# A change to a kernel

A Trainium2 kernel in Tile for eight cores. Each change is traced through the code before it is run; then its result is given, and at the end why.

## The inputs

From the reference program:

~~~python
kernel_name = 'mk_decoder_postln_d1_seqx_r8_d3d1ed'
~~~

The reference program's inputs, by name, type and shape, before any split over the cores:

~~~text
x: bfloat16 [64, 64, 256]
ctx_2048: bfloat16 [64, 64, 256]
L0_attn_qkv_w: bfloat16 [768, 256]
L0_attn_qkv_b: bfloat16 [768]
L0_attn_out_w: bfloat16 [256, 256]
L0_attn_out_b: bfloat16 [256]
L0_attn_alibi_slopes: bfloat16 [16]
L0_xattn_Wh: bfloat16 [2, 128, 128]
L0_xattn_wg_w: bfloat16 [256, 256]
L0_xattn_wo_w: bfloat16 [256, 256]
L0_xattn_gn_gamma: bfloat16 [256]
L0_xattn_gn_beta: bfloat16 [256]
L0_ffn_gate_w: bfloat16 [64, 256]
L0_ffn_experts_w1: bfloat16 [64, 176, 256]
L0_ffn_experts_w2: bfloat16 [64, 256, 176]
L0_ffn_shared_gate_up: bfloat16 [704, 256]
L0_ffn_shared_down: bfloat16 [256, 352]
~~~

## The kernel

This version passes the check below. Parts that the changes do not touch are left out, as marked.

~~~python
import contextlib
import functools
import math
import ml_dtypes
import numpy as np
import concourse.bass as bass
import concourse.tile as tile
from concourse import mybir
from concourse.libnrt import ArmIdentity, get_dma_mask_from_physical
AXES = ("core_a", "core_b", "hbm")
BF = mybir.dt.bfloat16
F32 = mybir.dt.float32
ALU = mybir.AluOpType
ACT = mybir.ActivationFunctionType
AX = mybir.AxisListType
NEG = -1.0e9
def input_shard_spec():
    return {
        "x": (AXES, None, None),
        "ctx_2048": (AXES, None, None),
        "L0_ffn_experts_w1": (AXES, None, None),
        "L0_ffn_experts_w2": (AXES, None, None),
    }
def _tables():
# ... lines 25 to 33 left out
    on = np.zeros((128, 2, 32))
# ... lines 35 to 45 left out
    t2["later"] = np.tile(np.where((p[:, None] >= 64) & (idx_[None, :] < p[:, None] - 64), 1.0, 0.0), (1, 2))
    t2["wq"] = np.where((p[:, None] - 32) // 8 == 0, 1.0, np.tile(-idx_[None, :], (128, 2)))
# ... lines 48 to 56 left out
    D = np.where(expo[None] <= 0, gam[:, None, None] ** expo[None], 0.0)
    D = D / np.sqrt(D.sum(-1))[:, None, :] / math.sqrt(128.0)
# ... lines 59 to 70 left out
def kernel(tc, ins, outs):
    nc = tc.nc
    out = outs[0]
    GROUPS = [list(range(8))]
    tabs = _tables()
    dram = [nc.inline_tensor(tb, name="tbl%d" % i) for i, (tb, _) in enumerate(tabs)]
    with contextlib.ExitStack() as outer:
        cp = outer.enter_context(tc.sbuf_pool(name="const", bufs=1))
        wp = outer.enter_context(tc.sbuf_pool(name="work", bufs=2))
        early = contextlib.ExitStack()
        ep = early.enter_context(tc.sbuf_pool(name="early", bufs=1))
        early_ps = contextlib.ExitStack()
        pp = early_ps.enter_context(tc.psum_pool(name="ps", bufs=1))
        taken = iter([7, 6, 0, 1, 2, 3, 0, 1, 4, 5, 6, 7,
                      0, 1, 2, 3, 4, 5, 6, 7, 0, 1, 4, 5, 2, 3, 2, 4, 5, 6, 7, 3,
                      2, 3, 0, 1, 6, 4, 5, 2, 3, 2, 6, 7, 0, 1, 2, 3,
                      4, 5, 0, 1, 2, 3, 0, 6, 7, 1, 2, 4, 5])
        def ps(dt=F32):
            return pp.tile([128, 512 if dt == F32 else 1024], dt, name="ps", tag="b%d" % next(taken))
        def pw(dt=F32):
            return [ps(dt), ps(dt)]
        nc.scalar.preload_act_table_set("natural_log_exp_and_others")
        wall = cp.tile([128, 8, 5888], BF, name="wall")
        sall = cp.tile([128, 8, 64], F32, name="sall")
        x_sb = ep.tile([128, 4, 256], BF, name="x_sb", tag="g7")
        nc.sync.dma_start(out=x_sb[:], in_=ins["x"][:, :, :].rearrange("b (s t) d -> (b s) t d", t=4))
        Ts = [(cp if i in (0, 2, 3) else ep).tile([128, tb.shape[1]], BF if i < 3 else F32, name="T%d" % i) for i, (tb, _) in enumerate(tabs)]
        TO = {n: (i, a, b) for i, (_, o) in enumerate(tabs) for n, (a, b) in o.items()}
        def tb_(n):
            i, a, b = TO[n]
            return Ts[i][:, a:b]
        nc.scalar.dma_start(out=Ts[0][:], in_=dram[0][:, :])
        wqkv = ep.tile([128, 6, 256], BF, name="wqkv", tag="g12")
        nc.sync.dma_start(out=wqkv[:], in_=ins["L0_attn_qkv_w"][:, :].rearrange("(c p) h -> p c h", p=128))
        slop = ep.tile([128, 16], BF, name="slop")
        nc.scalar.dma_start(out=slop[:], in_=ins["L0_attn_alibi_slopes"][:].rearrange("(o n) -> o n", o=1).broadcast_to([128, 16]))
        rows = ep.tile([6, 128], BF, name="rows")
        nc.scalar.dma_start(out=rows[:], in_=ins["L0_attn_qkv_b"][:].rearrange("(m p) -> m p", p=128))
        nc.sync.dma_start(out=Ts[3][:], in_=dram[3][:, :])
        sl24 = ep.tile([56, 2], BF, name="sl24")
        nc.scalar.dma_start(out=sl24[32:56, :], in_=ins["L0_attn_alibi_slopes"][:].rearrange("(g n r) -> g n r", g=1, r=2).broadcast_to([3, 8, 2]))
        nc.sync.dma_start(out=Ts[1][:], in_=dram[1][:, :])
        RmX = ep.tile([128, 2, 128], BF, name="RmX")
        i1, a1, b1 = TO["later"]
        for hf in range(2):
            nc.sync.dma_start(out=RmX[:, hf, :], in_=dram[1][:, a1:b1])
        orow = ep.tile([1, 256], BF, name="orow")
        nc.sync.dma_start(out=orow[:], in_=ins["L0_attn_out_b"][:].rearrange("(o n) -> o n", o=1))
        outw = ep.tile([128, 2, 256], BF, name="outw")
        nc.sync.dma_start(out=outw[:], in_=ins["L0_attn_out_w"][:, :].rearrange("(c p) h -> p c h", p=128))
        gate = ep.tile([64, 256], BF, name="gate")
        nc.sync.dma_start(out=gate[:], in_=ins["L0_ffn_gate_w"][:, :])
        ctx_sb = ep.tile([128, 4, 256], BF, name="ctx_sb")
        nc.sync.dma_start(out=ctx_sb[:], in_=ins["ctx_2048"][:, :, :].rearrange("(t b) s d -> (b s) t d", b=2))
        wh = ep.tile([128, 2, 128], BF, name="wh")
        nc.sync.dma_start(out=wh[:], in_=ins["L0_xattn_Wh"][:, :, :].rearrange("h d e -> d h e"))
        w1a = ep.tile([128, 8, 256], BF, name="w1a", tag="g4")
        w1b = ep.tile([96, 4, 256], BF, name="w1b")
        w1d = ins["L0_ffn_experts_w1"]
        nc.sync.dma_start(out=w1a[:], in_=w1d[:, 0:128, :].rearrange("a i h -> i a h"))
        for e2 in range(2):
            nc.scalar.dma_start(out=w1b[48 * e2:48 * e2 + 48], in_=w1d[e2::2, 128:176, :].rearrange("a i h -> i a h"))
        w2n = cp.tile([128, 2, 8, 176], BF, name="w2n", tag="g6")
        for c in range(2):
            nc.sync.dma_start(out=w2n[:, c, :, :], in_=ins["L0_ffn_experts_w2"][:, c * 128:(c + 1) * 128, :].rearrange("a p i -> p a i"))
        wg = ep.tile([128, 2, 256], BF, name="wg")
        nc.sync.dma_start(out=wg[:], in_=ins["L0_xattn_wg_w"][:, :].rearrange("(c p) h -> p c h", p=128))
        wo = ep.tile([128, 2, 256], BF, name="wo")
        nc.sync.dma_start(out=wo[:], in_=ins["L0_xattn_wo_w"][:, :].rearrange("(c p) h -> p c h", p=128))
        gnb = ep.tile([128, 2, 256], BF, name="gnb")
        nc.sync.dma_start(out=gnb[:, 0, :], in_=ins["L0_xattn_gn_gamma"][:].rearrange("(o n) -> o n", o=1).broadcast_to([128, 256]))
        nc.sync.dma_start(out=gnb[:, 1, :], in_=ins["L0_xattn_gn_beta"][:].rearrange("(o n) -> o n", o=1).broadcast_to([128, 256]))
        sgu = cp.tile([128, 2, 3, 256], BF, name="sgu")
# ... lines 144 to 147 left out
        sdn = cp.tile([128, 2, 352], BF, name="sdn")
# ... lines 149 to 151 left out
        ones = cp.tile([1, 128], BF, name="ones")
        nc.vector.memset(ones[:], 1.0)
        onec = cp.tile([128, 1], BF, name="onec")
        nc.vector.memset(onec[:], 1.0)
        vP = ep.tile([128, 4, 8, 64], BF, name="vP", tag="g5")
        nc.gpsimd.memset(vP[:], 0.0)
        eps = cp.tile([128, 2], F32, name="eps")
        nc.gpsimd.memset(eps[:, 0:1], 1e-5)
        nc.gpsimd.memset(eps[:, 1:2], 1e-3)
        mhalf = cp.tile([128, 1], F32, name="mhalf")
        nc.gpsimd.memset(mhalf[:], -0.5)
        ev = [0]
        latest = {}
        def evac(out_ap, in_ap, eng=None):
            ev[0] += 1
            e = eng or ("v" if ev[0] % 2 else "s")
            latest[e] = nc.vector.tensor_copy(out_ap, in_ap) if e == "v" else nc.scalar.copy(out_ap, in_ap)
        def trans(dst, s):
            np_ = s.shape[0]
            nc.tensor.transpose(dst, s, ident[0:np_, 0:np_])
        order = contextlib.ExitStack()
        order.enter_context(tc.manual_schedule(engines={mybir.EngineType.PE}))
        warm = ep.tile([128, 512], BF, name="warm", tag="g2")
# ... lines 175 to 178 left out
        def keep_clock(dst, n, src):
            for _ in range(n):
                nc.tensor.matmul(dst, lhsT=ident, rhs=src, start=True, stop=True, skip_group_check=True)
        xT = ep.tile([128, 2, 512], BF, name="xT", tag="g8")
# ... lines 183 to 187 left out
        wqT = ep.tile([128, 2, 6, 128], BF, name="wqT", tag="g14")
# ... lines 189 to 199 left out
        bcol = ep.tile([128, 6], F32, name="bcol")
        nc.vector.tensor_copy(bcol[:], t[:, 0:6])
        bvc = ep.tile([128, 2], BF, name="bvc")
        nc.vector.tensor_copy(bvc[:], t[:, 4:6])
        qbs = ep.tile([128, 2, 2], F32, name="qbs")
        nc.vector.tensor_tensor(qbs[:], bcol[:, 0:2].unsqueeze(2).to_broadcast([128, 2, 2]),
                                tb_("par").unsqueeze(1).to_broadcast([128, 2, 2]), ALU.mult)
        qE = ep.tile([128, 2, 8, 2, 64], BF, name="qE", tag="g3")
        kT = ep.tile([128, 2, 512], BF, name="kT", tag="g11")
# ... lines 209 to 227 left out
        wmine = cp.tile([128, 5888], BF, name="wmine", tag="g0")
        wm1 = wmine[:, 0:2816].rearrange("p (m n) -> p m n", m=4)
        wm2 = wmine[:, 2816:5888].rearrange("p (m n) -> p m n", m=4)
        nc.gpsimd.memset(wm2[:, :, 512:768], 0.0)
        def weights1(g, e_, one):
            m2 = slice(2 * g, 2 * g + 2)
            for hc in range(2):
                t = one(BF)
                for a in range(4):
                    trans(t[:, a * 128:(a + 1) * 128], w1a[:, 4 * g + a, hc * 128:(hc + 1) * 128])
                for m in range(2):
                    trans(t[:, 512 + m * 96:608 + m * 96], w1b[:, 2 * g + m, hc * 128:(hc + 1) * 128])
                evac(wm1[:, m2, hc * 352:hc * 352 + 256], t[:, 0:512].rearrange("p (m n) -> p m n", m=2), e_[hc])
                evac(wm1[:, m2, hc * 352 + 256:hc * 352 + 352], t[:, 512:704].rearrange("p (m n) -> p m n", m=2), e_[hc])
                yield
        def send_w(sem, *cols, after=None):
            for lo, hi in cols:
                cc.remote_dma_broadcast_einops(wall[:, :, lo:hi], wmine[:, lo:hi], remote_sem=cc.sems[sem], repeat="R p f -> S p R f")
                if after is not None:
                    tc.add_manual_dep(cc.last_trigger.ins, after.ins.name, mybir.DependencyInfo(mybir.DependencyClass.Sync, mybir.DependencyReason.DATA), reason="rank loads first")
            cc.wait_inc(cc.sems[sem], 16 * len(cols), acquire=[wall[:, :, lo:hi] for lo, hi in cols])
        def weights2(g, e_, one):
            m2 = slice(2 * g, 2 * g + 2)
            t0, t1 = one(BF), one(BF)
            for a in range(4):
                for c in range(2):
                    trans(t0[:, (a * 2 + c) * 128:(a * 2 + c + 1) * 128], w2n[:, c, 4 * g + a, 0:128])
            for m in range(2):
                for c in range(2):
                    for e2 in range(2):
                        nc.tensor.transpose(t1[64 * e2:64 * e2 + 48, m * 256 + c * 128:m * 256 + (c + 1) * 128], w2n[:, c, 4 * g + 2 * m + e2, 128:176],
                                            ident, tile_position=(0, 64 * e2))
            yield
            for m in range(2):
                evac(wm2[:, 2 * g + m, 0:512], t0[:, m * 512:(m + 1) * 512], e_[0])
            for e2 in range(2):
                P = slice(64 * e2, 64 * e2 + 48)
                evac(wm2[P, m2, 512:768], t1[P, 0:512].rearrange("p (m n) -> p m n", m=2), e_[1])
            yield
        biasS = ep.tile([128, 4, 2, 64], BF, name="biasS")
        tmpS = ep.tile([128, 4, 2, 64], F32, name="tmpS", tag="g13")
        slv = slop[:].rearrange("p (c j r) -> p j c r", c=2, j=4)
        with tc.high_priority(), tc.issue_after(latest["wq"].ins):
            for pr, eng in ((0, nc.vector), (1, nc.gpsimd)):
                P = slice(64 * pr, 64 * pr + 64)
# ... lines 273 to 275 left out
        P = slice(32, 56)
        v32 = ep.tile([56, 2, 64], F32, name="v32")
        lo32 = ep.tile([56, 2, 64], F32, name="lo32")
        hi = ep.tile([56, 2, 64], BF, name="hi")
# ... lines 280 to 284 left out
        for hf in range(2):
            nc.gpsimd.tensor_tensor(RmX[P, hf, :].rearrange("p (r q) -> p r q", r=2), v32[P], lo32[P], ALU.add)
        mneg = ep.tile([128, 2, 4, 2, 4], BF, name="mneg")
        def scores(bh, jjs, banks_):
            tv = {jj: bk.rearrange("p (c b k) -> p c b k", c=2, b=4) for jj, bk in zip(jjs, banks_)}
            for jj in jjs:
                nc.tensor.matmul(tv[jj], lhsT=ident, rhs=biasS[:, jj, :, :].unsqueeze(2).to_broadcast([128, 2, 4, 64]), start=True, stop=False, skip_group_check=True)
            yield
            for c in range(2):
                for b4 in range(4):
                    b = bh * 4 + b4
                    for jj in jjs:
                        rp = slice(32 * jj, 32 * jj + 32)
                        nc.tensor.matmul(tv[jj][:, c, b4, :], lhsT=qE[rp, c, b].rearrange("p r q -> p (r q)"), rhs=kT[rp, c, b * 64:(b + 1) * 64],
                                         start=False, stop=True, skip_group_check=True, tile_position=(32 * jj, 0))
            for jj in jjs:
                nc.vector.tensor_reduce(mneg[:, bh, jj], tv[jj], axis=AX.X, op=ALU.max, negate=True)
            yield
        PT = ep.tile([128, 4, 2, 2, 2, 2, 64], BF, name="PT", tag="g2")
        selm = tb_("selm").rearrange("p (j c b n) -> p j c b n", j=4, c=2, b=2)
        def scores_t(hf):
            tt_ = [ps() for jj in range(4)]
            for c in range(2):
                for b2 in range(2):
                    for bp in range(2):
                        b = hf * 4 + b2 * 2 + bp
                        for jj in range(4):
                            rp = slice(32 * jj, 32 * jj + 32)
                            o = tt_[jj][64 * bp:64 * bp + 64, (c * 2 + b2) * 128:(c * 2 + b2 + 1) * 128]
                            nc.tensor.matmul(o, lhsT=kT[rp, c, b * 64:(b + 1) * 64], rhs=qE[rp, c, b].rearrange("p r q -> p (r q)"),
                                             start=c == 0 and b2 == 0, stop=False, skip_group_check=True, tile_position=(32 * jj, 64 * bp))
            return tt_
        def row_max(hf):
            mt = ps(BF)
            nc.tensor.transpose(mt[0:32, 0:128], mneg[:, hf].rearrange("p j c b -> p (j c b)"), ident)
            with tc.high_priority():
                evac(RmX[0:32, hf, :], mt[0:32, 0:128], "s")
        def soft(hf, tt_, jjs=range(4)):
            for jj in jjs:
                for c in range(2):
                    for b2 in range(2):
                        nc.tensor.matmul(tt_[jj][:, (c * 2 + b2) * 128:(c * 2 + b2 + 1) * 128], lhsT=selm[:, jj, c, b2, :], rhs=RmX[:, hf, :], start=False, stop=True, skip_group_check=True)
                nc.scalar.activation(PT[:, jj, hf].rearrange("p c b r q -> p (c b r q)"), tt_[jj][:], ACT.Exp)
        y = cp.tile([128, 4, 256], BF, name="y")
        cctx = tc.collective(replica_groups=GROUPS, shared_outs=[wall[:], sall[:]], sems=5)
        cc = cctx.__enter__()
        sc0 = scores(0, range(4), [ps()[:] for jj in range(4)])
        next(sc0)
        next(sc0)
        wqv = wqT[:].rearrange("p c m n -> p c (m n)")
        t = pw()
        for tt in range(4):
# ... lines 337 to 339 left out
        vv = vP[:].rearrange("p (a b) j (r e d) -> p a b j r e d", a=2, r=2, e=2)
# ... lines 341 to 344 left out
        oT = ep.tile([128, 2, 8, 64], BF, name="oT", tag="g10")
        onesP = tb_("onesP").rearrange("p (r n) -> p r n", r=2)
        def pv_half(hf, banks_):
            db = [bk[:, 0:256] for bk in banks_]
            ob = [bk[:, 256:512] for bk in banks_]
            for par_ in range(2):
                for jj in range(4):
                    for bp in range(2):
                        P = slice(64 * bp, 64 * bp + 64)
                        nc.tensor.matmul(db[bp][32 * jj:32 * jj + 32].rearrange("p (f q) -> p f q", f=4),
                                         lhsT=onesP[P, par_, :],
                                         rhs=PT[P, jj, hf, :, :, par_, :].rearrange("p c b q -> p (c b) q"),
                                         start=par_ == 0, stop=False, skip_group_check=True, tile_position=(64 * bp, 32 * jj))
            for c in range(2):
                for b2 in range(2):
                    for par_ in range(2):
                        for jj in range(4):
                            for bp in range(2):
                                P = slice(64 * bp, 64 * bp + 64)
                                nc.tensor.matmul(ob[bp][32 * jj:32 * jj + 32, (c * 2 + b2) * 64:(c * 2 + b2 + 1) * 64],
                                                 lhsT=vP[P, hf * 2 + b2, c * 4 + jj, par_ * 32:par_ * 32 + 32],
                                                 rhs=PT[P, jj, hf, c, b2, par_, :],
                                                 start=c == 0 and b2 == 0 and par_ == 0, stop=False, skip_group_check=True, tile_position=(64 * bp, 32 * jj))
            for bp in range(2):
                rc = wp.tile([128, 256], F32, name="rc")
                nc.scalar.activation(rc[:], db[bp], ACT.Ln)
                nc.scalar.activation(rc[:], rc[:], ACT.Exp, scale=-1.0)
                nc.vector.tensor_tensor(oT[:, :, bass.ds(hf * 4 + bp, 2, 2), :], ob[bp].rearrange("p (c b q) -> p c b q", c=2, b=2),
                                        rc[:].rearrange("p (c b q) -> p c b q", c=2, b=2), ALU.mult)
        st0 = scores_t(0)
        sc1 = scores(1, [0, 1], [w[:] for w in pw()])
        next(sc1)
        next(sc1)
        row_max(0)
        sc2 = scores(1, [2, 3], [w[:] for w in pw()])
        next(sc2)
        next(sc2)
        soft(0, st0)
        st1 = scores_t(1)
        row_max(1)
        soft(1, st1)
        cT = ep.tile([128, 2, 512], BF, name="cT", tag="g12")
        whT = ep.tile([128, 2, 128], BF, name="whT")
        for c in range(2):
            t = ps(BF)
            for tt in range(4):
                trans(t[:, tt * 128:(tt + 1) * 128], ctx_sb[:, tt, c * 128:(c + 1) * 128])
            trans(t[:, 512:640], wh[:, c, :])
            evac(cT[:, c], t[:, 0:512], "v")
            evac(whT[:, c], t[:, 512:640], "v")
        pv_half(0, pw())
        w1 = weights1(0, "vv", ps)
        next(w1)
        pv_half(1, pw())
        owT = ep.tile([128, 2, 256], BF, name="owT")
        gT = cp.tile([128, 2, 64], BF, name="gT")
        t = ps(BF)
        for c in range(2):
            for m in range(2):
                trans(t[:, (c * 2 + m) * 128:(c * 2 + m + 1) * 128], outw[:, m, c * 128:(c + 1) * 128])
        for hc in range(2):
            trans(t[:, 512 + hc * 64:576 + hc * 64], gate[:, hc * 128:(hc + 1) * 128])
        nc.vector.tensor_copy(owT[:].rearrange("p c n -> p (c n)"), t[:, 0:512])
        nc.vector.tensor_copy(gT[:].rearrange("p c (m r e) -> p c m r e", m=4, r=8), t[:, 512:640].rearrange("p (c r m e) -> p c m r e", c=2, r=8, m=4))
        next(w1)
        send_w(0, (0, 1408))
        t = ps()
        for c in range(2):
            nc.tensor.matmul(t[0:1, 0:256], lhsT=bvc[:, c:c + 1], rhs=owT[:, c, :], start=c == 0, stop=False, skip_group_check=True)
        nc.tensor.matmul(t[0:1, 0:256], lhsT=ones[:, 0:1], rhs=orow[:], start=False, stop=True, skip_group_check=True)
        brow = ep.tile([1, 256], BF, name="brow")
        nc.vector.tensor_copy(brow[:], t[0:1, 0:256])
        zb = [ps(), ps()]
# ... lines 418 to 421 left out
        K1 = ep.tile([128, 2, 512], BF, name="K1", tag="g14")
        for h in range(2):
            t = ps()
            nc.tensor.matmul(t[:], lhsT=wh[:, h, :], rhs=cT[:, h], start=True, stop=True)
            evac(K1[:, h], t[:], "s")
        oTf = oT[:].rearrange("p c b q -> p c (b q)")
        def half_stats(pieces, e, nm):
            n = len(pieces)
            mv = wp.tile([128, n, 2], F32, name="mv" + nm)
            for i in range(n):
                st = wp.tile([128, 6], F32, name="st")
                nc.vector.bn_stats(st[:], pieces[i])
                nc.vector.bn_aggr(mv[:, i, :], st[:])
            r = wp.tile([128, n], F32, name="rstd" + nm)
            nc.scalar.activation(r[:], mv[:, :, 1], ACT.Ln, bias=eps[:, e:e + 1])
            nc.scalar.activation(r[:], r[:], ACT.Exp, scale=-0.5)
            return mv, r
        def normalize(dst, srcs, mv, r, engs, nm):
            if "s" in engs:
                m = wp.tile([128, 2], F32, name="nmr" + nm)
                nc.vector.scalar_tensor_tensor(m[:], mv[:, :, 0], -1.0, r[:], ALU.mult, ALU.mult)
            for i in range(2):
                if engs[i] == "v":
                    nc.vector.tensor_scalar(dst[i], srcs[i], mv[:, i, 0:1], r[:, i:i + 1], ALU.subtract, ALU.mult)
                else:
                    latest["n"] = nc.scalar.activation(dst[i], srcs[i], ACT.Identity, bias=m[:, i:i + 1], scale=r[:, i:i + 1])
# ... lines 448 to 450 left out
        K2 = ep.tile([128, 2, 512], BF, name="K2", tag="g3")
        t_k2 = pw()
        for h in range(2):
            nc.tensor.matmul(t_k2[h][:], lhsT=whT[:, h, :], rhs=K1[:, h], start=True, stop=True)
        for h in range(2):
            evac(K2[:, h], t_k2[h][:], "s")
        w2 = weights2(0, "ss", ps)
        next(w2)
        keep_clock(t_k2[0][:], 3, cT[:, 0])
        x1b = ep.tile([128, 4, 256], BF, name="x1b")
# ... lines 461 to 466 left out
        x1T = ep.tile([128, 2, 4, 2, 64], BF, name="x1T", tag="g9")
        tx = [ps(BF), ps(BF)]
        for tt in range(2):
# ... lines 470 to 478 left out
        smine = ep.tile([128, 64], F32, name="smine")
# ... lines 480 to 488 left out
        w_sent = cc.last_trigger.ins
        cc.wait_inc(cc.sems[4], 16, acquire=[sall[:]], block_collective=True)
        Wga = ep.tile([128, 4, 256], BF, name="Wga", tag="g5")
        Wgm = ep.tile([128, 4, 256], BF, name="Wgm", tag="g3")
        Wbt = ep.tile([128, 4, 256], BF, name="Wbt", tag="g14")
# ... lines 494 to 501 left out
        V = ep.tile([128, 2, 512], BF, name="V", tag="g13")
# ... lines 503 to 507 left out
        for bh in range(2):
            evac(V[:, bh], t[bh][:], "vs"[bh])
        with tc.issue_after(w_sent):
            nc.gpsimd.tensor_tensor(Wbt[:], Wga[:], gnb[:, 1, :].unsqueeze(1).to_broadcast([128, 4, 256]), ALU.mult)
        for _ in weights1(1, "ss", ps):
            pass
        send_w(2, (1408, 2816))
        w2 = weights2(1, "ss", ps)
        next(w2)
        next(w2)
        early_ps.close()
        pa = outer.enter_context(tc.psum_pool(name="pa", bufs=1, reuse_waits="tile"))
        pr = outer.enter_context(tc.psum_pool(name="pr", bufs=4, reuse_waits="tile"))
        mid = contextlib.ExitStack()
        pc = mid.enter_context(tc.psum_pool(name="pc", bufs=1, reuse_waits="tile"))
        banks, turn = [pr] * 4, [0]
        def rot(dt=F32):
            turn[0] += 1
            pool = banks[turn[0] % len(banks)]
            return pool.tile([128, 512 if dt == F32 else 1024], dt, name="rot", tag="rot")
        ssum = ep.tile([128, 64], F32, name="ssum")
# ... lines 529 to 531 left out
        AT = ep.tile([128, 64], BF, name="AT")
        sneg = ep.tile([128, 64], F32, name="sneg")
# ... lines 534 to 536 left out
        ob = pc.tile([128, 2, 2, 2, 128], F32, name="ob")
        for g in range(2):
            for bh in range(2):
                for h in range(2):
                    P = slice(64 * h, 64 * h + 64)
                    nc.tensor.matmul(ob[64 * bh:64 * bh + 64, h, g], lhsT=AT[P, :], rhs=V[P, bh, g * 256:(g + 1) * 256], start=g == 0, stop=True, skip_group_check=True, tile_position=(64 * h, 64 * bh))
        sguT = cp.tile([128, 2, 2, 352], BF, name="sguT")
        sdT = cp.tile([128, 3, 256], BF, name="sdT")
        tsg = []
        def shared_w1(*hcs):
            for hc in hcs:
                t = rot(BF)
                for g in range(2):
                    for k in range(3):
                        n = 128 if k < 2 else 96
                        trans(t[:, g * 352 + k * 128:g * 352 + k * 128 + n], sgu[0:n, g, k, hc * 128:(hc + 1) * 128])
                tsg.append(t)
        def shared_w2():
            t = rot(BF)
            tv = t[:, 0:768].rearrange("p (k h) -> p k h", k=3)
            for k in range(3):
                n = 128 if k < 2 else 96
                for c in range(2):
                    trans(tv[0:n, k, c * 128:(c + 1) * 128], sdn[:, c, k * 128:k * 128 + n])
            nc.scalar.copy(sdT[:, 0:2], tv[:, 0:2])
            nc.scalar.copy(sdT[0:96, 2], tv[0:96, 2])
        G = ep.tile([128, 4, 256], BF, name="G", tag="g11")
        dg = ep.tile([128, 4, 128], BF, name="dg", tag="Rm")
# ... lines 565 to 569 left out
        GT = ep.tile([128, 2, 2, 4, 64], BF, name="GT", tag="g8")
        GTf = GT[:].rearrange("p c h b s -> p c (h b s)")
        x2b = cp.tile([128, 4, 256], BF, name="x2b")
        x2T = cp.tile([128, 2, 2, 2, 128], BF, name="x2T")
        zt = [pa.tile([128, 256], F32, name="z", tag="acc%d" % i) for i in range(2)]
        zs = [z[:] for z in zt]
        keep_clock(zs[0], 5, cT[:, 0, 0:256])
        mid.close()
        pr2 = outer.enter_context(tc.psum_pool(name="pr2", bufs=2, reuse_waits="tile"))
        gts = []
        for c in range(2):
# ... lines 581 to 593 left out
        for i in range(2):
            zt.append(pr2.tile([128, 512], F32, name="rot", tag="rot"))
            zs.append(zt[-1][:, 0:256])
            nc.tensor.matmul(zs[2 + i], lhsT=ident, rhs=x1b[:, 2 + i, :], start=True, stop=False, skip_group_check=True)
        def z_out(t):
            for c in range(2):
                nc.tensor.matmul(zs[t], lhsT=GTf[:, c, t::4], rhs=wo[:, c, :], start=False, stop=c == 1, skip_group_check=True)
# ... lines 601 to 611 left out
        comb = cp.tile([128, 4, 64], BF, name="comb")
        mk = cp.tile([128, 4, 64], BF, name="mk")
        rk = cp.tile([128, 4, 64], BF, name="rk")
        cmax = cp.tile([1, 2, 32], F32, name="cmax")
        dp = outer.enter_context(tc.tile_pool(name="scratch", bufs=1, space=bass.MemoryType.DRAM))
        rts = [dp.tile([128, 2, 128], BF, name="rt%d" % g) for g in range(2)]
        lts, nms, m8s, ees, sms, rtb = {}, {}, {}, {}, {}, {}
        def x2_t(g):
            t = rot(BF)
            for c in range(2):
                for i in range(2):
                    trans(t[:, (c * 2 + i) * 128:(c * 2 + i + 1) * 128], x2b[:, 2 * g + i, c * 128:(c + 1) * 128])
            with tc.issue_after(latest["mk"].ins) if g else contextlib.nullcontext():
                evac(x2T[:, g].rearrange("p c i n -> p (c i n)"), t[:, 0:512], "v")
        def logits(g):
# ... lines 627 to 631 left out
            m8s[g] = m8 = wp.tile([128, 2, 8], F32, name="m8")
            for i in range(2):
                nc.vector.max(m8[:, i, :], lg[:, i])
            nm = wp.tile([128, 2], F32, name="nm8")
# ... lines 636 to 638 left out
        def exps(g):
            lg, m8, nm = lts[g], m8s[g], nms[g]
            ees[g] = ee = wp.tile([128, 2, 64], F32, name="ee")
            sms[g] = sm = wp.tile([128, 2], F32, name="sm")
            e6 = wp.tile([128, 6], F32, name="e6")
            for i in range(2):
                nc.scalar.activation(ee[:, i], lg[:, i], ACT.Exp, bias=nm[:, i:i + 1])
                latest["e"] = nc.scalar.activation(e6[:], m8[:, i, 0:6], ACT.Exp, bias=nm[:, i:i + 1], accum_out=sm[:, i:i + 1])
        def ranks(g):
            mkf = mk[:, 2 * g:2 * g + 2].rearrange("p i e -> p (i e)")
            rtb[g] = rt = rot()
            nc.tensor.matmul(rt[:, 0:128], lhsT=tb_("tri"), rhs=mkf, start=True, stop=True, skip_group_check=True)
            nc.tensor.matmul(rt[:, 128:256], lhsT=mkf, rhs=tb_("tri"), start=False, stop=True, skip_group_check=True)
            nc.tensor.matmul(rt[0:1, 256:384], lhsT=onec[:], rhs=mkf, start=False, stop=True, skip_group_check=True)
            nc.vector.tensor_copy(rk[:, 2 * g:2 * g + 2].rearrange("p i e -> p (i e)"), rt[:, 0:128])
        def weights(g):
            rc6 = wp.tile([128, 2], F32, name="rc6")
            nc.vector.reciprocal(rc6[:], sms[g][:])
            for i in range(2):
                nc.vector.scalar_tensor_tensor(comb[:, 2 * g + i], ees[g][:, i], rc6[:, i:i + 1], mk[:, 2 * g + i], ALU.mult, ALU.mult)
        def publish(g):
            RT = wp.tile([128, 2, 128], BF, name="RT")
            nc.scalar.copy(RT[:, 0, :], rtb[g][:, 128:256])
            ct = rot(BF)
            trans(ct[:, 0:128], comb[:, 2 * g:2 * g + 2].rearrange("p i e -> p (i e)"))
            nc.vector.tensor_copy(RT[:, 1, :], ct[:, 0:128])
            nc.sync.dma_start(out=rts[g][:], in_=RT[:])
            nc.vector.tensor_reduce(cmax[:, g, :], rtb[g][0:1, 256:384].rearrange("p (i s e) -> p s i e", i=2, e=2), axis=AX.XY, op=ALU.max)
# ... lines 667 to 669 left out
        w1v = wall[:, :, 0:2816].rearrange("p r (m n) -> p r m n", m=4)
        w2v = wall[:, :, 2816:5888].rearrange("p r (m n) -> p r m n", m=4)
        def build_sel(gr, rk_, x, sel=None, tiles=(0, 1)):
            g, q = gr
            if sel is None:
                sel = fp.tile([128, 2, 32, 16], BF, name="sel" + x, bufs=1 if x else 3)
            for i in tiles:
                nc.vector.tensor_tensor(sel[:, i], iota, rk_[:, 2 * g + i, 16 * q:16 * q + 16].unsqueeze(1).to_broadcast([128, 32, 16]), ALU.is_equal)
            return sel
        loads = []
        def load_ranks(gr, x):
            g, q = gr
            rb = fp.tile([128, 8, 2, 128], BF, name="rb" + x, bufs=1 if x else 3)
            src = rts[g][:].rearrange("(i q k j) w n -> q i k (j w n)", i=2, q=4, k=2)[q]
            for i in range(2):
                for k in range(2):
                    p = 64 * i + 32 * k
                    loads.append(nc.sync.dma_start(out=rb[p:p + 32].rearrange("p j w n -> p (j w n)"), in_=src[i, k].unsqueeze(0).to_broadcast([32, 2048])))
            return rb
        def sel_t(gr, rb, r, x):
            st = fp.tile([128, 8, 128], BF, name="selT" + x, bufs=1 if x else 2)
            nc.vector.scalar_tensor_tensor(st[:], rb[:, :, 0, :], slot[:, r:r + 1], rb[:, :, 1, :], ALU.is_equal, ALU.mult)
            return st
        def gather(gr, sel, x):
            g, q = gr
            xg = fp.tile([128, 2, 16, 2, 32], BF, name="xg" + x, bufs=1 if x else 2)
            for i in range(2):
                for hc in range(2):
                    t = rot()
                    nc.tensor.matmul(t[:], lhsT=x2b[:, 2 * g + i, hc * 128:(hc + 1) * 128], rhs=sel[:, i].rearrange("p s e -> p (s e)"), start=True, stop=True)
                    evac(xg[:, hc, :, i, :], t[:].rearrange("p (s e) -> p e s", s=32), "vs"[(hc + i) % 2])
            return xg
        def w_of(q, e):
            return w1v[:, e // 2, q, :]
        def w2_of(q, e):
            return w2v[:, e // 2, q, :]
        def up_main(gr, xg, x):
            q = gr[1]
            hA = fp.tile([128, 16, 64], BF, name="hA" + x, bufs=1 if x else 2)
            for half in range(2):
                t = rot()
                for k in range(8):
                    e = half * 8 + k
                    for hc in range(2):
                        o = hc * 352 + (e % 2) * 128
                        nc.tensor.matmul(t[:, k * 64:(k + 1) * 64], lhsT=w_of(q, e)[:, o:o + 128], rhs=xg[:, hc, e].rearrange("p i s -> p (i s)"),
                                         start=k == 0 and hc == 0, stop=hc == 1, skip_group_check=True)
                nc.scalar.activation(hA[:, half * 8:half * 8 + 8, :].rearrange("p e n -> p (e n)"), t[:], ACT.Silu)
            return hA
        def up_tail(gr, xg, x):
            q = gr[1]
            hB = fp.tile([128, 8, 64], BF, name="hB" + x, bufs=1 if x else 2)
            t = rot()
            for k in range(8):
                for hc in range(2):
                    for e2 in range(2):
                        o = hc * 352 + 256 + e2 * 48
                        n = min(64, 704 - o)
                        nc.tensor.matmul(t[64 * e2:64 * e2 + n, k * 64:(k + 1) * 64], lhsT=w_of(q, 2 * k)[:, o:o + n], rhs=xg[:, hc, 2 * k + e2].rearrange("p i s -> p (i s)"),
                                         start=k == 0 and hc == 0, stop=hc == 1, skip_group_check=True, tile_position=(0, 64 * e2))
            nc.scalar.activation(hB[:].rearrange("p e n -> p (e n)"), t[:], ACT.Silu)
            return hB
        def down(gr, hA, hB, x):
            q = gr[1]
            ys = fp.tile([128, 4, 2, 256], BF, name="ys" + x, bufs=1 if x else 2)
# ... lines 735 to 743 left out
            for kk in range(4):
                for kp in range(2):
                    for i in range(2):
                        for e2 in range(2):
                            k = kp * 4 + kk
                            p = 64 * i + 32 * kp
                            P = slice(64 * e2, 64 * e2 + 48)
# ... lines 751 to 756 left out
        def combine(gr, st, ys, last=False):
            g = gr[0]
            for j in range(8):
                for i in range(2):
                    P = slice(64 * i, 64 * i + 64)
                    nc.tensor.matmul(acc[i][:, g], lhsT=st[P, j, :], rhs=ys[P, j // 2, j % 2, :], start=False, stop=last and j == 7, skip_group_check=True, tile_position=(64 * i, 0))
        def routed(grs, rk_, r, x="", extra={}, after={}, late={}, last={}):
            sels, rbs = {}, {}
            def prep(n):
                if n < len(grs):
                    sels[n] = build_sel(grs[n], rk_, x)
            def prep2(n):
                if n < len(grs):
                    rbs[n] = load_ranks(grs[n], x)
# ... lines 771 to 799 left out
        hss = {}
        def shared_mm(g, k, p_):
            n = 128 if k < 2 else 96
            for gu in range(2):
                for hc in range(2):
                    nc.tensor.matmul(p_[0:n, gu * 256:(gu + 1) * 256], lhsT=sguT[:, hc, gu, k * 128:k * 128 + n], rhs=x2T[:, g, hc].rearrange("p i n -> p (i n)"),
                                     start=gu == 0 and hc == 0, stop=hc == 1, skip_group_check=True)
            return p_
        def shared_up(g, k, p_=None):
            n = 128 if k < 2 else 96
            p_ = p_ or shared_mm(g, k, rot())
            sg = fp.tile([128, 256], BF, name="sg")
            nc.scalar.activation(sg[0:n], p_[0:n, 0:256], ACT.Silu)
            hss[g, k] = hs_ = fp.tile([128, 256], BF, name="hs", bufs=3)
            nc.vector.tensor_tensor(hs_[0:n], sg[0:n], p_[0:n, 256:512], ALU.mult)
        def residual(g):
            for i in range(2):
                nc.tensor.matmul(acc[i][:, g], lhsT=ident, rhs=x2b[:, 2 * g + i, :], start=g == 0, stop=False, skip_group_check=True)
        def shared_down(g, k):
            n = 128 if k < 2 else 96
            for i in range(2):
                nc.tensor.matmul(acc[i][:, g], lhsT=hss[g, k][0:n, i * 128:(i + 1) * 128], rhs=sdT[0:n, k, :], start=False, stop=False, skip_group_check=True)
        early.close()
        fp = outer.enter_context(tc.sbuf_pool(name="ffn", bufs=2, reuse_waits="tile"))
        part = functools.partial
        def w_late():
            send_w(3, (4352, 5888), after=loads[-1])
        def up_down(ups, downs):
            for gk in downs:
                shared_down(*gk)
            for gk in ups:
                shared_up(*gk)
# ... lines 832 to 836 left out
        with tc.high_priority():
# ... lines 838 to 844 left out
            su = [shared_mm(0, 0, pa.tile([128, 512], F32, name="su", tag="acc0"))]
# ... lines 846 to 848 left out
            tl = wp.tile([128, 1], BF, name="tl")
            with tc.issue_after(latest["e"].ins):
                tli = nc.scalar.activation(tl[:], ees[1][:, 1, 0:1], ACT.Silu)
            su.append(shared_mm(0, 1, pa.tile([128, 512], F32, name="su", tag="acc1")))
            ranks(1)
        weights(0)
        def mid1():
            publish(0)
            weights(1)
        def mid2():
            with tc.issue_after(tli.ins):
                for k in range(2):
                    shared_up(0, k, su[k])
            acc.extend(pa.tile([128, 2, 256], F32, name="acc%d" % i, tag="acc%d" % i) for i in range(2))
        acc = []
        yall = cp.tile([128, 8, 1024], BF, name="yall", tag="g0")
# ... lines 865 to 869 left out
        over = cp.tile([1, 32], F32, name="over")
        nc.vector.tensor_tensor(over[:], cmax[:, 0], cmax[:, 1], ALU.max)
        c1 = cp.tile([1, 1], F32, name="c1")
        nc.vector.tensor_reduce(c1[:], over[:], axis=AX.X, op=ALU.max)
        ci = cp.tile([1, 2], mybir.dt.int32, name="ci")
        nc.vector.tensor_copy(ci[:, 0:1], c1[:])
        call = nc.values_load(ci[:, 0:1], min_val=0, max_val=128)
        with tc.If(call > 32, preferred_fallthrough_block=False):
            past = fp.tile([1, 32], F32, name="past", bufs=1)
# ... lines 879 to 883 left out
            with tc.For_i(0, turns) as _:
                t8 = fp.tile([1, 8], F32, name="t8", bufs=1)
                i8 = fp.tile([1, 8], mybir.dt.uint32, name="i8", bufs=1)
                nc.vector.max(t8[:], over[:])
                nc.vector.max_index(i8[:], t8[:], over[:])
                p_ = nc.values_load(i8[:, 0:1], min_val=0, max_val=31)
                base = (p_ % 8) * 5888
                o1 = nc.s_assert_within(base + (p_ // 8) * 704, 0, 7 * 5888 + 3 * 704)
                o2 = nc.s_assert_within(base + (p_ // 8) * 768 + 2816, 2816, 7 * 5888 + 3 * 768 + 2816)
                wx = fp.tile([128, 1472], BF, name="wx", bufs=1)
                nc.vector.tensor_copy(wx[:, 0:704], wf[:, bass.ds(o1, 704)])
                nc.vector.tensor_copy(wx[:, 704:1472], wf[:, bass.ds(o2, 768)])
                for e2 in range(2):
                    P = slice(64 * e2, 64 * e2 + 48)
                    xh = fp.tile([128, 2, 512], BF, name="xh", bufs=1)
# ... lines 899 to 905 left out
                    wv = fp.tile([128, 4, 1], F32, name="wv", bufs=1)
                    nc.vector.scalar_tensor_tensor(wv[:], rk[:, :, bass.ds(p_ * 2 + e2, 1)], -96.0, comb[:, :, bass.ds(p_ * 2 + e2, 1)], ALU.is_ge, ALU.mult)
                    yo = fp.tile([128, 4, 256], BF, name="yo", bufs=1)
# ... lines 909 to 916 left out
        def ln3(g, on_act):
            mv = wp.tile([128, 2, 2], F32, name="mv3")
            r = wp.tile([128, 2], F32, name="rstd3")
            for i in range(2):
                st = wp.tile([128, 6], F32, name="st3")
# ... lines 922 to 929 left out
            m = wp.tile([128, 1], F32, name="nmr3")
# ... lines 931 to 933 left out
        def send(g, go, wait):
            H = slice(512 * g, 512 * g + 512)
            for arm in tc.SwitchCoreId([mybir.EngineType.Pool], n=128):
# ... lines 937 to 939 left out
                for t in go:
                    T = slice(256 * t, 256 * t + 256)
                    cc.remote_dma(yall[:, rank, T], y[:, t, :], remote_sem=cc.sems[g], pid=dst.pnc, routing_id=dst.rid,
                                  dma_engine_mask=get_dma_mask_from_physical(arm.pa.phys, dst.phys))
                if rank == 0 and wait:
                    total = 2 * sum(bin(get_dma_mask_from_physical(c.pa.phys, dst.phys)).count("1") for c in chip)
                    cc.wait_inc(cc.sems[g], total, acquire=[yall[:, :, H]])
            if wait:
                nc.sync.dma_start(out=ov[:, :, 2 * g:2 * g + 2, :].rearrange("p r t d -> p r (t d)"), in_=yall[:, :, H])
        with tc.collective(replica_groups=GROUPS, shared_outs=[yall[:]], sems=2) as cc:
# ... lines 950 to 958 left out
~~~

## The check

Each version is built for the chip and then run in the instruction-level simulator with its race detector on. The run must end, and the outputs must be finite and agree with the reference within bounds. A version can fail by a data race, a semaphore race, a deadlock, NaN or inf, wrong values, a read of memory that it has not written, or a refusal by the build. The simulator fills memory that was never written with NaN and refuses most reads of bytes that still belong to an earlier tile. Tile gives a tile its slot at its first write; tiles of one tag take their slots in the order in which the code first writes them, while other ready work may be reordered; a deadlock over slots is found when the kernel is built.

## Change 1, to the kernel above

~~~diff
--- before.py
+++ after.py
@@ -81,10 +81,10 @@
         ep = early.enter_context(tc.sbuf_pool(name="early", bufs=1))
         early_ps = contextlib.ExitStack()
         pp = early_ps.enter_context(tc.psum_pool(name="ps", bufs=1))
-        taken = iter([7, 6, 0, 1, 2, 3, 0, 1, 4, 5, 6, 7,
-                      0, 1, 2, 3, 4, 5, 6, 7, 0, 1, 4, 5, 2, 3, 2, 4, 5, 6, 7, 3,
-                      2, 3, 0, 1, 6, 4, 5, 2, 3, 2, 6, 7, 0, 1, 2, 3,
-                      4, 5, 0, 1, 2, 3, 0, 6, 7, 1, 2, 4, 5])
+        taken = iter([0, 1, 2, 3, 4, 5, 2, 3, 6, 7, 1, 0,
+                      2, 3, 4, 5, 6, 7, 1, 0, 2, 3, 6, 7, 4, 5, 4, 5, 6, 7, 1, 0, 4,
+                      5, 2, 3, 4, 5, 6, 7, 1, 0, 4, 5, 2, 3, 6, 7,
+                      1, 0, 2, 3, 4, 5, 2, 6, 7, 1, 0, 3, 4])
         def ps(dt=F32):
             return pp.tile([128, 512 if dt == F32 else 1024], dt, name="ps", tag="b%d" % next(taken))
         def pw(dt=F32):
@@ -226,7 +226,7 @@
                 else:
                     nc.scalar.activation(kT[:, c, :], t[:], ACT.Identity, bias=bcol[:, 3:4])
         wmine = cp.tile([128, 5888], BF, name="wmine", tag="g0")
-        wm1 = wmine[:, 0:2816].rearrange("p (m n) -> p m n", m=4)
+        wm1 = wmine[:, 0:2816].rearrange("p (h m n) -> p h m n", h=2, m=4)
         wm2 = wmine[:, 2816:5888].rearrange("p (m n) -> p m n", m=4)
         nc.gpsimd.memset(wm2[:, :, 512:768], 0.0)
         def weights1(g, e_, one):
@@ -237,8 +237,8 @@
                     trans(t[:, a * 128:(a + 1) * 128], w1a[:, 4 * g + a, hc * 128:(hc + 1) * 128])
                 for m in range(2):
                     trans(t[:, 512 + m * 96:608 + m * 96], w1b[:, 2 * g + m, hc * 128:(hc + 1) * 128])
-                evac(wm1[:, m2, hc * 352:hc * 352 + 256], t[:, 0:512].rearrange("p (m n) -> p m n", m=2), e_[hc])
-                evac(wm1[:, m2, hc * 352 + 256:hc * 352 + 352], t[:, 512:704].rearrange("p (m n) -> p m n", m=2), e_[hc])
+                evac(wm1[:, hc, m2, 0:256], t[:, 0:512].rearrange("p (m n) -> p m n", m=2), e_[hc])
+                evac(wm1[:, hc, m2, 256:352], t[:, 512:704].rearrange("p (m n) -> p m n", m=2), e_[hc])
                 yield
         def send_w(sem, *cols, after=None):
             for lo, hi in cols:
@@ -318,7 +318,7 @@
             mt = ps(BF)
             nc.tensor.transpose(mt[0:32, 0:128], mneg[:, hf].rearrange("p j c b -> p (j c b)"), ident)
             with tc.high_priority():
-                evac(RmX[0:32, hf, :], mt[0:32, 0:128], "s")
+                evac(RmX[0:32, hf, :], mt[0:32, 0:128], "sv"[hf])
         def soft(hf, tt_, jjs=range(4)):
             for jj in jjs:
                 for c in range(2):
@@ -326,7 +326,7 @@
                         nc.tensor.matmul(tt_[jj][:, (c * 2 + b2) * 128:(c * 2 + b2 + 1) * 128], lhsT=selm[:, jj, c, b2, :], rhs=RmX[:, hf, :], start=False, stop=True, skip_group_check=True)
                 nc.scalar.activation(PT[:, jj, hf].rearrange("p c b r q -> p (c b r q)"), tt_[jj][:], ACT.Exp)
         y = cp.tile([128, 4, 256], BF, name="y")
-        cctx = tc.collective(replica_groups=GROUPS, shared_outs=[wall[:], sall[:]], sems=5)
+        cctx = tc.collective(replica_groups=GROUPS, shared_outs=[wall[:], sall[:]], sems=6)
         cc = cctx.__enter__()
         sc0 = scores(0, range(4), [ps()[:] for jj in range(4)])
         next(sc0)
@@ -366,7 +366,7 @@
                                                  rhs=PT[P, jj, hf, c, b2, par_, :],
                                                  start=c == 0 and b2 == 0 and par_ == 0, stop=False, skip_group_check=True, tile_position=(64 * bp, 32 * jj))
             for bp in range(2):
-                rc = wp.tile([128, 256], F32, name="rc")
+                rc = wp.tile([128, 256], F32, name="rc", bufs=4)
                 nc.scalar.activation(rc[:], db[bp], ACT.Ln)
                 nc.scalar.activation(rc[:], rc[:], ACT.Exp, scale=-1.0)
                 nc.vector.tensor_tensor(oT[:, :, bass.ds(hf * 4 + bp, 2, 2), :], ob[bp].rearrange("p (c b q) -> p c b q", c=2, b=2),
@@ -380,22 +380,12 @@
         next(sc2)
         next(sc2)
         soft(0, st0)
+        w1 = weights1(0, "vv", ps)
+        next(w1)
+        send_w(0, (0, 704))
         st1 = scores_t(1)
         row_max(1)
         soft(1, st1)
-        cT = ep.tile([128, 2, 512], BF, name="cT", tag="g12")
-        whT = ep.tile([128, 2, 128], BF, name="whT")
-        for c in range(2):
-            t = ps(BF)
-            for tt in range(4):
-                trans(t[:, tt * 128:(tt + 1) * 128], ctx_sb[:, tt, c * 128:(c + 1) * 128])
-            trans(t[:, 512:640], wh[:, c, :])
-            evac(cT[:, c], t[:, 0:512], "v")
-            evac(whT[:, c], t[:, 512:640], "v")
-        pv_half(0, pw())
-        w1 = weights1(0, "vv", ps)
-        next(w1)
-        pv_half(1, pw())
         owT = ep.tile([128, 2, 256], BF, name="owT")
         gT = cp.tile([128, 2, 64], BF, name="gT")
         t = ps(BF)
@@ -406,24 +396,32 @@
             trans(t[:, 512 + hc * 64:576 + hc * 64], gate[:, hc * 128:(hc + 1) * 128])
         nc.vector.tensor_copy(owT[:].rearrange("p c n -> p (c n)"), t[:, 0:512])
         nc.vector.tensor_copy(gT[:].rearrange("p c (m r e) -> p c m r e", m=4, r=8), t[:, 512:640].rearrange("p (c r m e) -> p c m r e", c=2, r=8, m=4))
-        next(w1)
-        send_w(0, (0, 1408))
+        pv_half(0, pw())
+        cT = ep.tile([128, 2, 512], BF, name="cT", tag="g12")
+        whT = ep.tile([128, 2, 128], BF, name="whT")
+        def ctx_t(c):
+            t = ps(BF)
+            for tt in range(4):
+                trans(t[:, tt * 128:(tt + 1) * 128], ctx_sb[:, tt, c * 128:(c + 1) * 128])
+            trans(t[:, 512:640], wh[:, c, :])
+            evac(cT[:, c], t[:, 0:512], "v")
+            evac(whT[:, c], t[:, 512:640], "v")
+        ctx_t(0)
         t = ps()
         for c in range(2):
             nc.tensor.matmul(t[0:1, 0:256], lhsT=bvc[:, c:c + 1], rhs=owT[:, c, :], start=c == 0, stop=False, skip_group_check=True)
         nc.tensor.matmul(t[0:1, 0:256], lhsT=ones[:, 0:1], rhs=orow[:], start=False, stop=True, skip_group_check=True)
         brow = ep.tile([1, 256], BF, name="brow")
         nc.vector.tensor_copy(brow[:], t[0:1, 0:256])
+        pv_half(1, pw())
+        ctx_t(1)
+        next(w1)
+        send_w(5, (1408, 2112))
         zb = [ps(), ps()]
         zs = [zb[t % 2][:, (t // 2) * 256:(t // 2 + 1) * 256] for t in range(4)]
         for g in range(2):
             nc.tensor.matmul(zb[g][:].rearrange("p (t d) -> p t d", t=2), lhsT=ident, rhs=x_sb[:, g::2, :], start=True, stop=False, skip_group_check=True)
             nc.tensor.matmul(zb[g][:], lhsT=ones[:], rhs=brow[:].unsqueeze(1).to_broadcast([1, 2, 256]), start=False, stop=False, skip_group_check=True)
-        K1 = ep.tile([128, 2, 512], BF, name="K1", tag="g14")
-        for h in range(2):
-            t = ps()
-            nc.tensor.matmul(t[:], lhsT=wh[:, h, :], rhs=cT[:, h], start=True, stop=True)
-            evac(K1[:, h], t[:], "s")
         oTf = oT[:].rearrange("p c b q -> p c (b q)")
         def half_stats(pieces, e, nm):
             n = len(pieces)
@@ -448,6 +446,11 @@
         for t in range(4):
             for c in range(2):
                 nc.tensor.matmul(zs[t], lhsT=oTf[:, c, t::4], rhs=owT[:, c], start=False, stop=c == 1, skip_group_check=True)
+        K1 = ep.tile([128, 2, 512], BF, name="K1", tag="g14")
+        for h in range(2):
+            t = ps()
+            nc.tensor.matmul(t[:], lhsT=wh[:, h, :], rhs=cT[:, h], start=True, stop=True)
+            evac(K1[:, h], t[:], "s")
         K2 = ep.tile([128, 2, 512], BF, name="K2", tag="g3")
         t_k2 = pw()
         for h in range(2):
@@ -511,7 +514,7 @@
             nc.gpsimd.tensor_tensor(Wbt[:], Wga[:], gnb[:, 1, :].unsqueeze(1).to_broadcast([128, 4, 256]), ALU.mult)
         for _ in weights1(1, "ss", ps):
             pass
-        send_w(2, (1408, 2816))
+        send_w(2, (704, 1408), (2112, 2816))
         w2 = weights2(1, "ss", ps)
         next(w2)
         next(w2)
@@ -667,7 +670,7 @@
         fp = None
         iota = tb_("iota").rearrange("p (s e) -> p s e", s=32)
         slot = tb_("slot")
-        w1v = wall[:, :, 0:2816].rearrange("p r (m n) -> p r m n", m=4)
+        w1v = wall[:, :, 0:2816].rearrange("p r (h m n) -> p r h m n", h=2, m=4)
         w2v = wall[:, :, 2816:5888].rearrange("p r (m n) -> p r m n", m=4)
         def build_sel(gr, rk_, x, sel=None, tiles=(0, 1)):
             g, q = gr
@@ -699,8 +702,8 @@
                     nc.tensor.matmul(t[:], lhsT=x2b[:, 2 * g + i, hc * 128:(hc + 1) * 128], rhs=sel[:, i].rearrange("p s e -> p (s e)"), start=True, stop=True)
                     evac(xg[:, hc, :, i, :], t[:].rearrange("p (s e) -> p e s", s=32), "vs"[(hc + i) % 2])
             return xg
-        def w_of(q, e):
-            return w1v[:, e // 2, q, :]
+        def w_of(q, e, hc):
+            return w1v[:, e // 2, hc, q, :]
         def w2_of(q, e):
             return w2v[:, e // 2, q, :]
         def up_main(gr, xg, x):
@@ -711,8 +714,8 @@
                 for k in range(8):
                     e = half * 8 + k
                     for hc in range(2):
-                        o = hc * 352 + (e % 2) * 128
-                        nc.tensor.matmul(t[:, k * 64:(k + 1) * 64], lhsT=w_of(q, e)[:, o:o + 128], rhs=xg[:, hc, e].rearrange("p i s -> p (i s)"),
+                        o = (e % 2) * 128
+                        nc.tensor.matmul(t[:, k * 64:(k + 1) * 64], lhsT=w_of(q, e, hc)[:, o:o + 128], rhs=xg[:, hc, e].rearrange("p i s -> p (i s)"),
                                          start=k == 0 and hc == 0, stop=hc == 1, skip_group_check=True)
                 nc.scalar.activation(hA[:, half * 8:half * 8 + 8, :].rearrange("p e n -> p (e n)"), t[:], ACT.Silu)
             return hA
@@ -723,9 +726,8 @@
             for k in range(8):
                 for hc in range(2):
                     for e2 in range(2):
-                        o = hc * 352 + 256 + e2 * 48
-                        n = min(64, 704 - o)
-                        nc.tensor.matmul(t[64 * e2:64 * e2 + n, k * 64:(k + 1) * 64], lhsT=w_of(q, 2 * k)[:, o:o + n], rhs=xg[:, hc, 2 * k + e2].rearrange("p i s -> p (i s)"),
+                        o = hc * 1408 + q * 352 + 256 + e2 * 48
+                        nc.tensor.matmul(t[64 * e2:64 * e2 + 64, k * 64:(k + 1) * 64], lhsT=wall[:, k, o:o + 64], rhs=xg[:, hc, 2 * k + e2].rearrange("p i s -> p (i s)"),
                                          start=k == 0 and hc == 0, stop=hc == 1, skip_group_check=True, tile_position=(0, 64 * e2))
             nc.scalar.activation(hB[:].rearrange("p e n -> p (e n)"), t[:], ACT.Silu)
             return hB
@@ -888,10 +890,12 @@
                 nc.vector.max_index(i8[:], t8[:], over[:])
                 p_ = nc.values_load(i8[:, 0:1], min_val=0, max_val=31)
                 base = (p_ % 8) * 5888
-                o1 = nc.s_assert_within(base + (p_ // 8) * 704, 0, 7 * 5888 + 3 * 704)
+                o1 = nc.s_assert_within(base + (p_ // 8) * 352, 0, 7 * 5888 + 3 * 352)
+                o3 = nc.s_assert_within(base + (p_ // 8) * 352 + 1408, 1408, 7 * 5888 + 3 * 352 + 1408)
                 o2 = nc.s_assert_within(base + (p_ // 8) * 768 + 2816, 2816, 7 * 5888 + 3 * 768 + 2816)
                 wx = fp.tile([128, 1472], BF, name="wx", bufs=1)
-                nc.vector.tensor_copy(wx[:, 0:704], wf[:, bass.ds(o1, 704)])
+                nc.vector.tensor_copy(wx[:, 0:352], wf[:, bass.ds(o1, 352)])
+                nc.vector.tensor_copy(wx[:, 352:704], wf[:, bass.ds(o3, 352)])
                 nc.vector.tensor_copy(wx[:, 704:1472], wf[:, bass.ds(o2, 768)])
                 for e2 in range(2):
                     P = slice(64 * e2, 64 * e2 + 48)
~~~

### Trace

1. The hunks in order.
 - `taken`: a new bank order for the `ps` pool.
 - `wm1`: `wmine[:, 0:2816]` becomes (h, m, n), h = 2, m = 4, n = 352.
 - `weights1`: the evacuation targets follow.
 - `row_max`: the second half evacuates on the Vector engine.
 - `sems=6`.
 - `rc`: `bufs=4`.
 - `weights1(0)` is split: its first half runs before `scores_t(1)` with `send_w(0, (0, 704))`; its second half runs after `ctx_t(1)` with `send_w(5, (1408, 2112))`.
 - `cT`/`whT` move into `ctx_t`; the out-weight transposes, `pv_half` and `brow` are reordered; K1 moves behind the z matmuls.
 - `send_w(2, ...)` has two ranges.
 - `w1v`, `w_of`, `up_main`, `up_tail` and the overflow loop (`o1`, new `o3`) read the new layout.

2. `taken`. Old list: 12+20+16+13 = 61 entries; new list: 12+21+15+13 = 61. Printed calls from `sc0` through `tx`: 4+2+4+2+1+2+4+1+2+2+1+2+1+1+1+2+2+2+2+2 = 40. `weights1(1)` and `weights2(1)` add 4. That leaves 17 for the omitted parts. Taking 12 before `sc0` and 5 after `tx` fits the old list: `sc0` 0-3, t 4,5, `st0` 6,7,0,1. The new first twelve are the old ones under the renaming 7→0, 6→1, 0→2, 1→3, 2→4, 3→5, 4→6, 5→7, and the renaming holds through `sc2`. The start is therefore equivalent.

3. New assignment: `sc0` 2,3,4,5; t 6,7; `st0` 1,0,2,3; `sc1` 6,7; `row_max(0)` 4; `sc2` 5,4; first `weights1` half 5; `st1` 6,7,1,0; `row_max(1)` 4; owT's t 5; `pv_half(0)` 2,3; `ctx_t(0)` 4; brow's t 5; `pv_half(1)` 6,7; `ctx_t(1)` 1; second `weights1` half 0; `zb` 4,5; K1 2,3; `t_k2` 6,7; `weights2(0)` 1,0; `tx` 2,3; five unseen 4,5,2,6,7; `weights1(1)` 1,0; `weights2(1)` 3,4.

4. PE order is manual, so a tile whose bank's earlier tile still needs a later PE instruction would deadlock.
 - `weights1` on 5 follows `sc2[0]`, whose `tensor_reduce` is issued by the second `next(sc2)`.
 - `st1` on 6,7 follows the reduced `sc1`; on 1,0 it follows `st0` jj 0 and 1, read by the exps of `soft(0, st0)`.
 - `pv_half(0)` on 2,3 follows `st0` jj 2 and 3, likewise read.
 - `row_max(1)` on 4 follows `sc2[1]`, reduced; `ctx_t(0)` on 4 then waits for the RmX copy, which `soft(1)` needed already.
 - owT's t on 5 follows the `weights1` tile, evacuated before the yield; brow's t on 5 follows owT's and gT's copies.
 - `pv_half(1)` on 6,7, `ctx_t(1)` on 1 and `weights1` on 0 take `st1` jj 0, 1, 2, 3, all read in `soft(1, st1)`.
 No cycle up to here.

5. `zb` stays open from its identity matmuls to normalization, on 4,5. K1 takes 2,3, `t_k2` 6,7 and `weights2(0)` 1,0, none of them 4 or 5. Does K1 on 2,3 wait for something later? Its predecessor is `pv_half(0)`, finished by the multiply into `oT`. `t_k2[0]` is written again by `keep_clock` after `next(w2)`, and no printed allocation takes 6 before that. The overlap closes.

6. The tail swaps roles: the first two unseen tiles now take `zb`'s banks and the last two `t_k2`'s, where the old list had it the other way. `zb`'s readers are the statistics and normalize calls, which depend on no later PE result in the printed lines. The lines between are left out. `weights1(1)` on 1,0 needs `weights2(0)` evacuated: is its second `next` earlier? `w2` is rebound to `weights2(1)` after `weights1(1)`, and the printed lines from `evac(V...` to `weights1(1)` hold no `next(w2)`, so it lies in the omitted lines before that. `weights2(1)` on 3,4 follows `tx[1]` and the first unseen tile. The old list also reused that unseen tile's bank, 2, in this tail (for `weights1(1)`), so its readers stand earlier.

7. Layout. A column is hc·1408 + m·352 + n. g=0, hc=0 writes m=0,1: columns 0-703, each as 0:256 plus 256:352. That is `send_w(0, (0, 704))`. hc=1 writes 1408-2111, sent on sem 5. g=1 writes 704-1407 and 2112-2815, sent on sem 2. The union is exactly 0-2815, all on 128 partitions. Each range is written in program order before its send; the first send follows one `next(w1)`, which completes hc=0.

8. Semaphores. Index 5 exists with `sems=6`. Sem 2 carries two broadcasts; `cc.wait_inc(cc.sems[sem], 16 * len(cols), ...)` waits for 32, the full total, so no partial count can stand for one range. Sems 0 and 5 each see one broadcast and a wait for 16. The early send stands after `cctx.__enter__()`, and each core's trigger precedes its own wait, so symmetric cores do not hold each other. `wall` has no earlier printed writer.

9. `row_max(1)` on the Vector engine: a bf16 PSUM read into SBUF, partitions 0-31. The Trainium skill's PSUM page allows any dtype for Vector reads at element alignment. Rows 32-55 and 64 up of RmX have other writers, unchanged.

10. Moved names. `cT` (tag g12) still follows `wqkv`. K1 (g14) lies after `wqT` and before `Wbt`; K2 (g3) after `qE`, whose last reader is `scores_t(1)`. K1's matmuls read both halves of `cT` after `ctx_t(0)` and `ctx_t(1)`. `brow` reads `owT` and `bvc`, both written earlier; `zb` reads `brow` after its copy. `rc` grows by two 1 KiB slots; a full sum cannot be formed because the tables' widths are omitted.

11. `up_main`: `w1v[:, e // 2, hc, q, :]` with o = 0 or 128. For e=0, q=0, hc=1: columns 1408-1535, the hc=1 weights of expert 0. For e=15, q=3, hc=1: rank 7, 2464+128 to 2719, the odd expert's block. Both right.

12. `up_tail`: o = hc·1408 + q·352 + 256 + e2·48, always 64 wide. q=0, hc=0, e2=0: 256-319, where 48 are useful. q=1, hc=0, e2=1: 656-719, so 16 columns belong to sem 2's range. q=3, hc=0, e2=1: 1360-1423, reaching sem 5's. q=3, hc=1, e2=1: 2768-2831, so 16 columns of `wm2` in `wall`. Are those unwritten? `wm2` m=0 columns 0:512 are filled on all partitions by `weights2(0)`. Its send is in an omitted part, but `w2_of(0, ...)` needs that same data. The junk is finite and lands only in rows 48-63 and 112-127.

13. Does junk reach the result? `P = slice(64 * e2, 64 * e2 + 48)` in `down` takes 48 rows, and `wm2[:, :, 512:768]` is zeroed before its partial fill; the rest of `down` is left out. The old code also left junk in those rows: at hc=0, e2=0, o=256 with n=64. Accumulation: k=0, hc=0 starts both 64-row halves, which are different quadrants; per the Trainium skill's PSUM page, later columns find clear bits and overwrite, then hc=1 adds. The old 48-row last case is now a uniform 64, so no row gets a mismatched group.

14. Overflow loop. For p_=31: base 7·5888, q=3; o1 = 41216+1056, the stated maximum; o3 adds 1408. `wx` 0:352 holds hc=0 and 352:704 hc=1, the order the 704-wide copy gave. All 704 columns are written and the reads stay inside `wf`.

15. Weighing. No fault stands. The riskiest new access is the 16-column overrun in `up_tail`, closed by the fully written neighbouring ranges and the 48-row slice in `down`. Next come the rotated banks across the omitted tail, closed by the generator rebinding and by the old list's own reuse of the unseen tile. Remaining doubt lies in SBUF space and the omitted lines. The forecast is that the changed version runs through and agrees with the reference.

Verdict before the run: it passes the check (chance of passing: 82 in 100).

### Result

The version passed the check.

## Why change 1 passed

A near version failed with a data race:

~~~text
concourse.bass_interp.WorkerRaceCondition: Worker process crashed during simulation: 1 (exit code 1), 2 (exit code 1), 3 (exit code 1), 4 (exit code 1), 5 (exit code 1), 6 (exit code 1), 7 (exit code 1), 8 (exit code 1)
Worker 1 raised bass_rust.RaceCondition: Multi-core race on wall_107: prior op issued by core 5, current op issued by core 5 (detected on core 0)
WRITE(wall_107) without proper synchronization with prior op WRITE(wall_107) that updates collective_5_88 to 4, but this WRITE only waited on collective_5_88 >= 0.
[cut]
~~~

From that version to this one:

~~~diff
--- before.py
+++ after.py
@@ -515,5 +515,5 @@
         for _ in weights1(1, "ss", ps):
             pass
-        send_w(2, (1408, 2816))
+        send_w(2, (704, 1408), (2112, 2816))
         w2 = weights2(1, "ss", ps)
         next(w2)
~~~

The send ranges had to be cut anew because the layout of `wm1` changed. With (h, m, n), pair g=0 fills columns 0-703 and 1408-2111, and pair g=1 fills 704-1407 and 2112-2815. `send_w(0, (0, 704))` and `send_w(5, (1408, 2112))` carry the first pair; `send_w(2, (704, 1408), (2112, 2816))` carries the second. The four ranges are disjoint and add up to 2816, so each of columns 0-2815 of `wmine` is pushed once by each core.

The near version kept `send_w(2, (1408, 2816))`. Columns 1408-2111 were then pushed twice by each sender, on sems 5 and 2. The message reports a WRITE of `wall_107` by core 5 after an earlier WRITE by core 5, detected on core 0, with the current one having waited only on `collective_5_88 >= 0`; that name is likely the slot of sem 5. `cc.wait_inc` is by default only a declaration: it holds back later accesses by this core to the acquired buffer, and by the message core 5's second push had waited for nothing that shows its first push landed on core 0. Nothing orders the two writes. By the printed sends, columns 704-1407 also went unsent there; the message does not show that.

The deciding rule comes from the message and the settled meaning of `wait_inc`; the overlap is read from the code.

On a chip. No chip run of this version is shown, and a pass in the simulator leaves that open.

The trace in hindsight. The forecast was right. Step 7 decided it: four blocks of 704 columns, each assigned to one send, union 0-2815; the recount agrees. Step 8 is false in its reason "each core's trigger precedes its own wait, so symmetric cores do not hold each other": a default `wait_inc` executes nothing and holds no engine, so there was no such wait to order; its count of 32 for sem 2 stands. The counts of 61, 40 and 17, the bank table, the overrun columns 704-719, 1408-1423 and 2816-2831, and the loop offsets recount correctly. Steps 2, 6, 10 and 13 rested partly on left-out lines: the five unseen tiles, the second `next(w2)`, the space sum, and `down`. The pass settles those doubts for the simulator.

To carry over. When a change reorders the columns of a buffer that is broadcast in pieces, recompute every send range against the new layout and check that the ranges tile the buffer without overlap, since a default `wait_inc` does not order a sender's second push into the same bytes after its first push's landing on another core.
